# A change to a kernel

A Trainium2 kernel in Tile for eight cores. Each change is traced through the code before it is run; then its result is given, and at the end why.

## The reference

~~~python
import numpy as np
import jax
import jax.numpy as jnp
def _softmax(x, axis=-1):
    return jax.nn.softmax(x, axis=axis)
def _gelu(x):
    return jax.nn.gelu(x, approximate=True)
def _silu(x):
    return jax.nn.silu(x)
def _sigmoid(x):
    return jax.nn.sigmoid(x)
def _layernorm(x, axis=-1, eps=1e-05):
    m = jnp.mean(x, axis=axis, keepdims=True)
    v = jnp.var(x, axis=axis, keepdims=True)
    return (x - m) / jnp.sqrt(v + eps)
def _scatter_add(tgt, idx, src, axis=0):
    return tgt.at[idx].add(src)
def _segment_sum(src, seg, n):
    return jax.ops.segment_sum(src, seg, n)
kernel_name = 'mk_adj_ffn_d1_adj_r2_0ff995'
def setup_float32(seed: int=0):
    np.random.seed(seed)
    _w = jnp.asarray
    def _rec_inputs():
        import jax
        import jax.numpy as jnp
        _gk = jax.random.key(0)
        x = -0.0002928 + 1 * jax.random.normal(jax.random.fold_in(_gk, 1), (4096, 128), jnp.float32)
        _w = (1.0 + jnp.arange(4096, dtype=jnp.float32)) ** (-0.5)
        _w = _w / _w.mean()
        _pij = jnp.clip(0.00390625 * _w[:, None] * _w[None, :], 0.0, 1.0)
        _a = jax.random.uniform(jax.random.fold_in(_gk, 2), (4096, 4096)) < _pij
        _a = jnp.logical_or(_a, jnp.eye(4096, dtype=bool))
        _af = _a.astype(jnp.float32)
        _af = _af * jax.random.uniform(jax.random.fold_in(_gk, 3), (4096, 4096), jnp.float32, 0.05, 6.10351e-05)
        adj = _af
        return (x, adj)
    x, adj = _rec_inputs()
    def _L0_gnn_setup():
        import jax, jax.numpy as jnp
        import numpy as np
        N_NODES = 8192
        D_FEAT = 128
        key = jax.random.key(0)
        k1, k2, k3 = jax.random.split(key, 3)
        x = jax.random.normal(k1, (N_NODES, D_FEAT), dtype=jnp.float32)
        adj_matrix = jax.random.uniform(k2, (N_NODES, N_NODES), dtype=jnp.float32) / N_NODES
        W = jax.random.normal(k3, (D_FEAT, D_FEAT), dtype=jnp.float32) / np.sqrt(D_FEAT)
        b = jnp.zeros((D_FEAT,), dtype=jnp.float32)
        return {'x': x, 'adj_matrix': adj_matrix, 'W': W, 'b': b}
    _L0_gnn_all = _L0_gnn_setup()
    _L0_gnn_in = {k: v for k, v in _L0_gnn_all.items() if k in ('W', 'b')}
    del _L0_gnn_all
    def _L0_ffn_setup():
        import jax, jax.numpy as jnp
        import numpy as np
        D_IN, D_HID, D_OUT = (128, 256, 128)
        N_EXPERTS, TOP_K = (64, 2)
        B, S = (8, 2048)
        key = jax.random.key(0)
        ks = jax.random.split(key, 8)
        scale_in = 1.0 / np.sqrt(D_IN)
        scale_hid = 1.0 / np.sqrt(D_HID)
        return {'x': jax.random.normal(ks[0], (B, S, D_IN), dtype=jnp.float32), 'Wr': jax.random.uniform(ks[1], (D_IN, N_EXPERTS), jnp.float32, -scale_in, scale_in), 'br': jax.random.uniform(ks[2], (N_EXPERTS,), jnp.float32, -scale_in, scale_in), 'W1': jax.random.uniform(ks[3], (N_EXPERTS, D_IN, D_HID), jnp.float32, -scale_in, scale_in), 'b1': jax.random.uniform(ks[4], (N_EXPERTS, D_HID), jnp.float32, -scale_in, scale_in), 'W2': jax.random.uniform(ks[5], (N_EXPERTS, D_HID, D_OUT), jnp.float32, -scale_hid, scale_hid), 'b2': jax.random.uniform(ks[6], (N_EXPERTS, D_OUT), jnp.float32, -scale_hid, scale_hid)}
    _L0_ffn_all = _L0_ffn_setup()
    _L0_ffn_in = {k: v for k, v in _L0_ffn_all.items() if k in ('Wr', 'br', 'W1', 'b1', 'W2', 'b2')}
    del _L0_ffn_all
    return {'x': x, 'adj': adj, 'L0_gnn_W': _L0_gnn_in['W'], 'L0_gnn_b': _L0_gnn_in['b'], 'L0_ffn_Wr': _L0_ffn_in['Wr'], 'L0_ffn_br': _L0_ffn_in['br'], 'L0_ffn_W1': _L0_ffn_in['W1'], 'L0_ffn_b1': _L0_ffn_in['b1'], 'L0_ffn_W2': _L0_ffn_in['W2'], 'L0_ffn_b2': _L0_ffn_in['b2']}
def reference_float32(x, adj, L0_gnn_W, L0_gnn_b, L0_ffn_Wr, L0_ffn_br, L0_ffn_W1, L0_ffn_b1, L0_ffn_W2, L0_ffn_b2):
    import jax
    import jax.numpy as jnp
    def _L0_gnn_ref(x, adj_matrix, W, b):
        import jax, jax.numpy as jnp
        import numpy as np
        N_NODES = 8192
        D_FEAT = 128
        h = jnp.einsum('nd,ed->ne', x, W) + b
        return jnp.matmul(adj_matrix, h)
    def _L0_ffn_ref(x, Wr, br, W1, b1, W2, b2):
        import jax, jax.numpy as jnp
        import numpy as np
        D_IN, D_HID, D_OUT = (128, 256, 128)
        N_EXPERTS, TOP_K = (64, 2)
        B, S = (8, 2048)
        Bx, Sx, D = x.shape
        xf = x.reshape(-1, D)
        T = xf.shape[0]
        E = Wr.shape[1]
        logits = xf @ Wr + br
        topk_logits, topk_idx = jax.lax.top_k(logits, TOP_K)
        gates = jax.nn.softmax(topk_logits, axis=1)
        combine = jnp.zeros((T, E), xf.dtype).at[jnp.arange(T)[:, None], topk_idx].add(gates)
        out = jnp.zeros((T, W2.shape[-1]), xf.dtype)
        for e in range(E):
            h = jax.nn.relu(xf @ W1[e] + b1[e])
            y = h @ W2[e] + b2[e]
            out = out + combine[:, e:e + 1] * y
        return out.reshape(Bx, Sx, -1)
    x = x + _L0_gnn_ref(_layernorm(x, axis=-1), adj, L0_gnn_W, L0_gnn_b)
    x = x + _L0_ffn_ref(_layernorm(x, axis=-1)[None], L0_ffn_Wr, L0_ffn_br, L0_ffn_W1, L0_ffn_b1, L0_ffn_W2, L0_ffn_b2)[0]
    return x
_drawn_inputs = setup_float32
def setup_float32(seed=0):
    import zlib
    import numpy as np
    out = dict(_drawn_inputs(seed))
    spreads = {'L0_gnn_b': (0.0, 0.1)}
    factors = {'L0_ffn_b1': 3.983}
    for name, (base, spread) in spreads.items():
        noise = np.random.default_rng([zlib.crc32(name.encode()), seed]).standard_normal(out[name].shape)
        drawn = base * np.exp(spread * noise) if base else spread * noise
        out[name] = jnp.asarray(drawn.astype(out[name].dtype))
    for name, factor in factors.items():
        out[name] = (out[name] * factor).astype(out[name].dtype)
    return out
def setup_inputs():
    return {k: jnp.asarray(v).astype(jnp.bfloat16) for k, v in setup_float32(0).items()}
def reference(**inputs):
    out = reference_float32(**{k: v.astype(jnp.float32) for k, v in inputs.items()})
    return jax.tree.map(lambda v: v.astype(jnp.bfloat16), out)
~~~

## The kernel

This version passes the check below. Parts that the changes do not touch are left out, as marked.

~~~python
from contextlib import ExitStack
import numpy as np
from concourse import mybir
import concourse.bass as bass
from concourse.libnrt import CoreAddress, get_dma_mask_from_physical, logical_to_physical_core_id
C = 32
NOV = 4
BF = mybir.dt.bfloat16
F32 = mybir.dt.float32
I32 = mybir.dt.int32
U32 = mybir.dt.uint32
Alu = mybir.AluOpType
Act = mybir.ActivationFunctionType
AX = mybir.AxisListType
PE = mybir.EngineType.PE
ACT = mybir.EngineType.Activation
DVE = mybir.EngineType.DVE
POOL = mybir.EngineType.Pool
EPS = 1e-5
PAD, TAKEN = -3.0e38, 3.0e38
XCH = [(0, 4), (4, 4), (8, 8), (16, 8), (24, 8)]
LN_POOL = [6, 9, 11, 14, 17, 20, 25]
LN_DVE = [22, 23, 26, 27, 28, 29, 30, 31]
CHA = [(0, 20), (20, 12)]
CHB = [(0, 16), (16, 10), (26, 6)]
def dma_mask(arm, a, b):
    return get_dma_mask_from_physical(*(logical_to_physical_core_id(c, arm.node_id_4) for c in (a, b)))
def input_shard_spec():
    return {}
def kernel(tc, ins, outs):
# ... lines 31 to 35 left out
    with ExitStack() as es:
        cst = es.enter_context(tc.sbuf_pool(name="cst", bufs=1))
        accp = es.enter_context(tc.psum_pool(name="accp", bufs=1))
        ptp = es.enter_context(tc.psum_pool(name="ptp", bufs=2))
        def sb(name, shape, dt=F32):
            return cst.tile(shape, dt, name=name)
        Wn = sb("Wn", [128, 128], BF)
        nc.scalar.dma_start(out=Wn[:], in_=ins["L0_gnn_W"])
        WT = sb("WT", [128, 128], BF)
# ... lines 45 to 51 left out
        for k, (lo, n) in enumerate(XCH):
# ... lines 53 to 57 left out
        for h, ch in enumerate((CHA, CHB)):
            for k, (lo, n) in enumerate(ch):
                t = sb(f"at{h}{k}", [128, n, 256], BF)
                nc.sync.dma_start_transpose(out=t[:], in_=mine[h, :, lo * 128:(lo + n) * 128])
                at[h].extend(t[:, j, :] for j in range(n))
        xo = sb("xo", [128, 4, 128], BF)
        xm = x.rearrange("(s p c h) d -> c p h s d", s=2, p=128, c=8, h=2)[bass.ds(pid, 1)]
        for h in range(2):
            nc.gpsimd.dma_start(out=xo[:, 2 * h:2 * h + 2, :], in_=xm[:, :, h].rearrange("o p s d -> (o p) s d"))
        b1 = sb("b1", [128, 256], BF)
        nc.gpsimd.memset(b1[64:128, :], 0.0)
        nc.gpsimd.dma_start(out=b1[0:64, :], in_=ins["L0_ffn_b1"])
        b2 = sb("b2", [64, 128], BF)
        nc.gpsimd.dma_start(out=b2[:], in_=ins["L0_ffn_b2"])
        w1 = sb("w1", [128, 64, 256], BF)
        w2 = sb("w2", [128, 64, 256], BF)
        def load_w1(k):
            e = slice(k * 8, (k + 1) * 8)
            nc.sync.dma_start(out=w1[:, e, :], in_=ins["L0_ffn_W1"][e].rearrange("e p f -> p e f"))
        def load_w2(k, queue=nc.sync):
            e = slice(k * 8, (k + 1) * 8)
            queue.dma_start(out=w2[:, e, :],
                            in_=ins["L0_ffn_W2"][e].rearrange("e (p s) f -> p e (s f)", s=2))
        for k in range(0, 8, 2):
# ... lines 82 to 87 left out
        epsc = sb("epsc", [128, 1])
        nc.gpsimd.memset(epsc[:], EPS)
        lns = []
        for k in range(4):
            t = sb(f"ln{k}", [128, 8, 128], BF)
            nc.gpsimd.memset(t[:, :, 127:128], 1.0)
            lns.append(t)
        onesf = sb("onesf", [128, 128])
        nc.gpsimd.memset(onesf[:], 1.0)
        ones = sb("ones", [128, 128], BF)
        nc.gpsimd.tensor_copy(ones[:], onesf[:])
        ident = sb("ident", [128, 128], BF)
        nc.gpsimd.affine_select(ident[:], onesf[:], pattern=[[1, 128]], compare_op=Alu.is_equal,
                                fill=0.0, base=0, channel_multiplier=-1)
        tri = sb("tri", [128, 128], BF)
        nc.gpsimd.affine_select(tri[:], onesf[:], pattern=[[1, 128]], compare_op=Alu.is_gt,
                                fill=0.0, base=0, channel_multiplier=-1)
        io_i = sb("io_i", [128, 64], I32)
        nc.gpsimd.iota(io_i[:], pattern=[[1, 64]], base=0, channel_multiplier=0)
        iota64 = sb("iota64", [128, 64], BF)
        nc.gpsimd.tensor_copy(iota64[:], io_i[:])
        io_c = sb("io_c", [128, 1], I32)
        nc.gpsimd.iota(io_c[:], pattern=[[0, 1]], base=0, channel_multiplier=1)
        iocol = sb("iocol", [64, 1], BF)
        nc.gpsimd.tensor_copy(iocol[:], io_c[0:64])
        ic_i = sb("ic_i", [128, 4, C, 4], I32)
        nc.gpsimd.iota(ic_i[:], pattern=[[0, 4], [1, C], [0, 4]], base=1, channel_multiplier=0)
        iotac = sb("iotac", [128, 4, C, 4], BF)
        nc.gpsimd.tensor_copy(iotac[:], ic_i[:])
        iv_i = sb("iv_i", [128, C, NOV], I32)
        nc.gpsimd.iota(iv_i[:], pattern=[[1, C], [C, NOV]], base=1, channel_multiplier=0)
        iotav = sb("iotav", [128, C * NOV], BF)
        nc.gpsimd.tensor_copy(iotav[:], iv_i[:].rearrange("p c e -> p (c e)"))
        em_i = sb("em_i", [128, 2, 4], I32)
        nc.gpsimd.iota(em_i[:, 0, :], pattern=[[0, 4]], base=0, channel_multiplier=1)
        nc.gpsimd.iota(em_i[:, 1, :], pattern=[[1, 4]], base=0, channel_multiplier=0)
        emm = sb("emm", [128, 4], I32)
        nc.vector.tensor_single_scalar(emm[:], em_i[:, 0, :], 3, Alu.bitwise_and)
        emask = sb("emask", [128, 4])
        nc.vector.tensor_tensor(emask[:], emm[:], em_i[:, 1, :], Alu.is_equal)
        nc.gpsimd.memzero(every[:])
        acc = accp.tile([128, 4, 128], F32, name="acc")
        misc = accp.tile([128, 512], F32, name="misc")
        gs_ps = misc[:, 0:64].rearrange("p (g t e) -> p g t e", g=4, t=4)
        gso_ps = misc[:, 64:64 + NOV]
        cnt_ps = misc[0:64, 72:200]
        base_ps = misc[:, 200:264]
        nbr_ps = misc[:, 264:328]
        bcol_ps = misc[0:64, 328:328 + NOV]
        eb_ps = misc[0:1, 336:336 + NOV]
        rt_ps = misc[:, 344:472]
        gv_ps = misc[:, 472:472 + 4 * NOV].rearrange("p (q b) -> p q b", q=4)
        xg = accp.tile([128, 4, C, 4], F32, name="xg")
        xnh = sb("xnh", [128, 4, 128], BF)
        M = sb("M", [128, 4, 64], BF)
        G = sb("G", [128, 4, 64], BF)
        posf = sb("posf", [128, 4, 64])
        posb = sb("posb", [128, 4, 64], BF)
        P = sb("P", [128, 4, 4, 4, C, 4], BF)
        Pov = sb("Pov", [128, 2, 4, C * NOV], BF)
        gv = sb("gv", [128, 4, NOV], BF)
        PT = sb("PT", [128, 17, 4, 128], BF)
        mx = sb("mx", [128, 4, 8])
        rstd = sb("rstd2", [128, 4])
        lg = sb("lg", [128, 4, 70])
        nc.gpsimd.memset(lg[:, :, 64:70], PAD)
        lgr = sb("lgr", [128, 4, 70])
        ebase = sb("ebase", [128, 4])
        nc.gpsimd.memset(ebase[:], float(np.e))
        def build_P(g, qs):
            for q in qs:
                nc.vector.tensor_tensor(
                    P[:, g, q],
                    posb[:, q, g * 16:(g + 1) * 16].rearrange("p (t e) -> p t e", t=4).unsqueeze(2)
                    .broadcast_to([128, 4, C, 4]), iotac[:], Alu.is_equal)
        def gather(g, qs):
            for q in qs:
                nc.tensor.matmul(xg[:], xnh[:, q, :], P[:, g, q], start=(q == 0), stop=(q == 3),
                                 skip_group_check=True)
        def transposes(g, h):
            pt = ptp.tile([128, 4, 2, 128], BF, name="pt", tag="pt")
            for t in range(4):
                for r in range(2):
                    nc.tensor.transpose(pt[:, t, r, :], P[:, g, 2 * h + r, t].rearrange("p c e -> p (c e)"), ident[:])
            return g, h, pt
        def keep(g, h, pt, parts=(0, 2)):
            d = PT[:, g * 4:g * 4 + 4, 2 * h:2 * h + 2, :]
            for t in parts:
                nc.scalar.copy(d[:, t:t + 2], pt[:, t:t + 2])
        e2 = sb("e2", [128, 4])
        gg = []
        def gates_1():
            dl = sb("dl", [128, 4])
            nc.vector.tensor_tensor(dl[:], mx[:, :, 1], mx[:, :, 0], Alu.subtract)
            nc.vector.tensor_tensor(dl[:], dl[:], rstd[:], Alu.mult)
            nc.gpsimd.tensor_tensor(e2[:], ebase[:], dl[:], Alu.pow)
        def gates_2():
            den = sb("den", [128, 4])
            nc.vector.tensor_scalar(den[:], e2[:], 1.0, None, Alu.add)
            g1 = sb("g1", [128, 4])
            nc.vector.reciprocal(g1[:], den[:])
            g2 = sb("g2", [128, 4])
            nc.vector.tensor_tensor(g2[:], e2[:], g1[:], Alu.mult)
            gd = sb("gd", [128, 4])
            nc.vector.tensor_tensor(gd[:], g1[:], g2[:], Alu.subtract)
            return g2, gd
        def gates_3():
            g2, gd = gg[0]
            top = sb("top", [128, 4, 64])
            for q in range(4):
                nc.vector.tensor_scalar(top[:, q, :], lg[:, q, 0:64], mx[:, q, 0:1], gd[:, q:q + 1],
                                        Alu.is_equal, Alu.mult)
            for q in range(4):
                nc.vector.scalar_tensor_tensor(G[:, q, :], top[:, q, :], g2[:, q:q + 1], M[:, q, :],
                                               Alu.add, Alu.mult)
        nm_i = sb("nm_i", [1, 1], I32)
        eb_i = sb("eb_i", [1, NOV], I32)
        wov = sb("wov", [128, 2, NOV, 256], BF)
        ind = sb("ind", [128, NOV], BF)
        nc.gpsimd.memset(ind[64:128, :], 0.0)
        nb = sb("nb", [64, 128], BF)
        fit = sb("fit", [128, 1])
        ovt = sb("ovt", [128, 4, 64])
        ss = sb("ss", [128, 2, 4])
        def count():
            for q in range(4):
                nc.tensor.matmul(cnt_ps, M[:, q, :], ones[:], start=(q == 0), stop=(q == 3))
        def plan_blocks():
            nb_i = sb("nb_i", [64, 128], I32)
            nc.vector.tensor_scalar(nb_i[:], cnt_ps, -1.0, 0.0, Alu.add, Alu.max)
            nc.vector.tensor_single_scalar(nb_i[:], nb_i[:], 5, Alu.logical_shift_right)
            nc.vector.tensor_copy(nb[:], nb_i[:])
        def plan_bases():
            nc.tensor.matmul(base_ps, nb[:], tri[0:64, 0:64], start=True, stop=True)
            nc.tensor.matmul(nbr_ps, nb[:], ident[0:64, 0:64], start=True, stop=True)
            nc.tensor.matmul(bcol_ps, tri[0:64, 0:64], nb[:, 0:NOV], start=True, stop=True)
        def plan_owners():
            bcol = sb("bcol", [64, 2, NOV])
            nc.vector.tensor_copy(bcol[:, 0, :], bcol_ps)
            nc.vector.tensor_tensor(bcol[:, 1, :], bcol_ps, nb[:, 0:NOV], Alu.add)
            ge = sb("ge", [64, 2, NOV])
            nc.vector.tensor_tensor(ge[:], bcol[:], iota64[0:64, 0:NOV].unsqueeze(1).broadcast_to([64, 2, NOV]),
                                    Alu.is_le)
            nc.vector.tensor_tensor(ind[0:64], ge[:, 0, :], ge[:, 1, :], Alu.subtract)
        def load_owners():
            nc.tensor.matmul(eb_ps, iocol[:], ind[0:64], start=True, stop=True)
            nc.vector.tensor_copy(eb_i[:], eb_ps)
            _, ebs = nc.values_load_multi_w_load_instructions(eb_i[:], engines=[POOL], min_val=0, max_val=63)
            for k, w in enumerate(("L0_ffn_W1", "L0_ffn_W2")):
                for b in range(NOV):
                    nc.gpsimd.dma_start(out=wov[:, k, b, :],
                                        in_=ins[w][bass.ds(ebs[b], 1)].rearrange("o (p s) f -> p (o s f)", s=k + 1))
        def slots_1():
            nbr = sb("nbr", [128, 64])
            nc.vector.tensor_copy(nbr[:], nbr_ps)
            tot = sb("tot", [128, 1])
            nc.vector.tensor_reduce(tot[:], nbr[:], AX.X, Alu.add)
            mxn = sb("mxn", [128, 1])
            nc.vector.tensor_reduce(mxn[:], nbr[:], AX.X, Alu.max)
            big = sb("big", [128, 1])
            nc.vector.tensor_single_scalar(big[:], tot[:], NOV + 0.5, Alu.is_gt)
            nc.vector.tensor_tensor(nm_i[:], mxn[0:1], big[0:1], Alu.mult)
            nc.vector.tensor_scalar(fit[:], big[:], -1.0, 1.0, Alu.mult, Alu.add)
            b32 = sb("b32", [128, 64])
            nc.vector.tensor_scalar(b32[:], base_ps, float(C), float(-C), Alu.mult, Alu.add)
            nc.vector.tensor_tensor(ovt[:], posf[:], b32[:].unsqueeze(1).broadcast_to([128, 4, 64]), Alu.add)
            nc.vector.scalar_tensor_tensor(ovt[:], posf[:], C + 0.5, ovt[:], Alu.is_gt, Alu.mult)
        def slots_2():
            nc.vector.tensor_reduce(ss[:, 0, :], ovt[:], AX.X, Alu.max)
            nc.vector.tensor_reduce(ss[:, 1, :], ovt[:], AX.X, Alu.add)
            nc.vector.tensor_tensor(ss[:, 1, :], ss[:, 1, :], ss[:, 0, :], Alu.subtract)
            nc.vector.tensor_scalar(ss[:], ss[:], fit[:], None, Alu.mult)
        Po = sb("Po", [128, 4, C * NOV], BF)
        def slots_3(k, engine):
            for q in range(4):
                engine.tensor_scalar(Pov[:, k, q], iotav[:], ss[:, k, q:q + 1], None, Alu.is_equal)
        with tc.psum_pool(name="gp", bufs=1) as gp:
            YT = gp.tile([128, 4, 128], F32, name="YT")
            ZT = gp.tile([128, 512], F32, name="ZT")
            LP = gp.tile([128, 2, 4, 64], F32, name="LP")
# ... lines 268 to 294 left out
            def drain(keep):
                while len(actq) > keep:
                    dst, src, sc, bi = actq.pop(0)
                    nc.scalar.activation(dst, src, Act.Identity, bias=bi, scale=sc)
# ... lines 299 to 327 left out
            wt_ps = ptp.tile([128, 128], BF, name="wt_ps", tag="pt")
# ... lines 329 to 337 left out
            with tc.manual_schedule(engines={PE}):
                for q in range(4):
                    nc.tensor.matmul(YT[:, q, :], xo[:, q, :], ident[:], start=(q == 0), stop=False,
                                     skip_group_check=True)
            def gnn(h, lo, hi):
                for jb in range(lo, hi):
                    nc.tensor.matmul(ZT[:, h * 256:(h + 1) * 256], lns[jb // 8][:, jb % 8, :], at[h][jb],
                                     start=(jb == 0), stop=(jb == 31), skip_group_check=True)
            def x1_part(h):
# ... lines 347 to 349 left out
                nc.tensor.matmul(YT[:, q0:q0 + 2, :], WT[:], ZTs[:].rearrange("d (r p) -> d r p", r=2),
                                 start=False, stop=True, skip_group_check=True)
                for r in range(2):
                    nc.tensor.matmul(acc[:, q0 + r, :], ZTs[:, r * 128:(r + 1) * 128], WT[:], start=False, stop=False,
                                     skip_group_check=True)
                x1T = sb(f"x1T{h}", [128, 2, 128])
                nc.scalar.copy(x1T[:], YT[:, q0:q0 + 2, :])
                for r in range(2):
                    nc.tensor.matmul(lgp[:, q0 + r, :], x1T[:, r, :], Wrc[:], start=True, stop=True)
            sds = [sb(f"sd{h}", [128, 2]) for h in range(2)]
            mvs = [sb(f"mr{h}", [128, 2, 2]) for h in range(2)]
            def top_part(h):
                q0, sd, mv = 2 * h, sds[h], mvs[h]
                st = sb(f"sr{h}", [128, 2, 6])
                for r in range(2):
                    nc.vector.bn_stats(st[:, r, :], acc[:, q0 + r, :])
                for r in range(2):
                    nc.vector.bn_aggr(mv[:, r, :], st[:, r, :])
                nc.scalar.activation(sd[:], mv[:, :, 1], Act.Sqrt, bias=epsc[:])
                for r in range(2):
                    nc.vector.scalar_tensor_tensor(lg[:, q0 + r, 0:64], brb[:], sd[:, r:r + 1], lgp[:, q0 + r, :],
                                                   Alu.mult, Alu.add)
                for r in range(2):
                    nc.vector.max(mx[:, q0 + r, 0:8], lg[:, q0 + r, 0:64])
                for r in range(2):
                    nc.vector.memset(mx[:, q0 + r, 2:8], PAD)
                for r in range(2):
                    nc.vector.match_replace(out=lgr[:, q0 + r, :], in_to_replace=mx[:, q0 + r, :],
                                            in_values=lg[:, q0 + r, :], imm_value=TAKEN)
                nc.vector.tensor_tensor(M[:, q0:q0 + 2, :], lgr[:, q0:q0 + 2, 0:64], lg[:, q0:q0 + 2, 0:64],
                                        Alu.not_equal)
            def norm_part(h):
                q0, sd, mv = 2 * h, sds[h], mvs[h]
                nc.vector.reciprocal(rstd[:, q0:q0 + 2], sd[:])
                nmr = sb(f"nr{h}", [128, 2])
                nc.vector.scalar_tensor_tensor(nmr[:], mv[:, :, 0], -1.0, rstd[:, q0:q0 + 2], Alu.mult, Alu.mult)
                for r in range(2):
                    nc.scalar.activation(xnh[:, q0 + r, :], acc[:, q0 + r, :], Act.Identity, bias=nmr[:, r:r + 1],
                                         scale=rstd[:, q0 + r:q0 + r + 1])
            def place_before():
                for r in range(2):
                    nc.tensor.matmul(pos[:, 2:4, :], ones[:],
                                     M[:, r, :].unsqueeze(1).broadcast_to([128, 2, 64]),
                                     start=(r == 0), stop=False, skip_group_check=True)
            def place(h, between=lambda: None):
                q0 = 2 * h
                if h == 0:
                    nc.tensor.matmul(pos[:, 0:2, :], tri[:], M[:, 0:2, :], start=True, stop=False,
                                     skip_group_check=True)
                    nc.tensor.matmul(pos[:, 1, :], ones[:], M[:, 0, :], start=False, stop=True,
                                     skip_group_check=True)
                else:
                    nc.tensor.matmul(pos[:, 2:4, :], tri[:], M[:, 2:4, :], start=False, stop=False,
                                     skip_group_check=True)
                    nc.tensor.matmul(pos[:, 3, :], ones[:], M[:, 2, :], start=False, stop=True,
                                     skip_group_check=True)
                between()
                nc.vector.scalar_tensor_tensor(posb[:, q0:q0 + 2, :], pos[:, q0:q0 + 2, :], 1.0, M[:, q0:q0 + 2, :],
                                               Alu.add, Alu.mult)
            def place_f(h):
                q0 = 2 * h
                nc.vector.scalar_tensor_tensor(posf[:, q0:q0 + 2, :], pos[:, q0:q0 + 2, :], 1.0, M[:, q0:q0 + 2, :],
                                               Alu.add, Alu.mult)
            def busy(bank, n):
                for _ in range(n):
                    nc.tensor.matmul(bank[:], ident[:], iotac[:], start=True, stop=True, skip_group_check=True)
            with tc.manual_schedule(engines={ACT, DVE, PE}):
                busy(xg, 12)
                gnn(0, 0, 32)
                busy(xg, 2)
                x1_part(0)
                top_part(0)
                norm_part(0)
                busy(xg, 2)
                gnn(1, 0, 11)
                place(0)
# ... lines 426 to 446 left out
                gates_1()
        ms = es.enter_context(tc.sbuf_pool(name="ms", bufs=2))
        gsl = sb("gsl", [128, 17])
        def gate_slots(*gs):
            for g in gs:
                for t in range(4):
                    tt = g * 4 + t
                    for q in range(4):
                        nc.tensor.matmul(gs_ps[:, g, t, :], P[:, g, q, t].rearrange("p c e -> p (c e)"),
                                         G[:, q, tt * 4:tt * 4 + 4], start=(q == 0), stop=(q == 3))
        def gate_sums(*gs):
            g, n = gs[0], len(gs)
            gsm = ms.tile([128, 4 * n, 4], F32, name="gsm", tag=f"gsm{n}")
            nc.vector.tensor_tensor(gsm[:], gs_ps[:, g:g + n].rearrange("p g t e -> p (g t) e"),
                                    emask[:].unsqueeze(1).broadcast_to([128, 4 * n, 4]), Alu.mult)
            nc.vector.tensor_reduce(gsl[:, g * 4:(g + n) * 4], gsm[:], AX.X, Alu.add)
        def take(nt, parts=1):
            xgs = ms.tile([128, 4, C, 4], BF, name="xgs", tag="xgs")
            n = nt // parts
            for t in range(0, nt, n):
                nc.scalar.copy(xgs[:, t:t + n], xg[:, t:t + n])
            return xgs
        def up(zp, nt, xgs, sel, lhs, between=lambda: None):
            hs = []
            for s in range(2):
                z = zp.tile([128, 4, C, 4], F32, name="z", tag=f"z{s}")
                nc.tensor.matmul(z[:, 0:nt], b1[:, s::2],
                                 sel.rearrange("p (t e) -> p t e", e=4).unsqueeze(2).broadcast_to([128, nt, C, 4]),
                                 start=True, stop=False, skip_group_check=True)
                for t in range(nt):
                    for i in range(4):
                        nc.tensor.matmul(z[:, t, :, i], lhs(w1, t * 4 + i, s, True), xgs[:, t, :, i],
                                         start=False, stop=(t == nt - 1 and i == 3), skip_group_check=True)
                h = ms.tile([128, 4, C, 4], BF, name="h", tag=f"h{s}")
                if s == 0:
                    nc.scalar.activation(h[:, 0:nt], z[:, 0:nt], Act.Relu)
                    between()
                else:
                    nc.vector.tensor_scalar(h[:, 0:nt], z[:, 0:nt], 0.0, None, Alu.max)
                hs.append(h)
            return hs
        def down(zp, nt, hs, lhs, halves=False):
            yTs = ms.tile([128, 4, C * 4], BF, name="yTs", tag="yTs")
            step = nt // 2 if halves else nt
            for lo in range(0, nt, step):
                yT = zp.tile([128, 4, C, 4], F32, name="yT", tag="z0" if lo else "yT")
                for s in range(2):
                    for t in range(step):
                        for i in range(4):
                            nc.tensor.matmul(yT[:, t, :, i], lhs(w2, (lo + t) * 4 + i, s, False), hs[s][:, lo + t, :, i],
                                             start=(s == 0 and t == 0 and i == 0),
                                             stop=(s == 1 and t == step - 1 and i == 3), skip_group_check=True)
                nc.scalar.copy(yTs[:, lo:lo + step], yT[:, 0:step].rearrange("p t c e -> p t (c e)"))
            return yTs
        def turn(nt, yTs, t0, halves=False):
            ys = ms.tile([128, 4, 128], BF, name="ys", tag="ys")
            step = nt // 2 if halves else nt
            for lo in range(0, nt, step):
                yp = ptp.tile([128, 4, 128], BF, name="yp", tag="pt")
                for t in range(step):
                    nc.tensor.transpose(yp[:, t, :], yTs[:, lo + t, :], ident[:])
                nc.vector.tensor_tensor(ys[:, lo:lo + step], yp[:, 0:step],
                                        gsl[:, t0 + lo:t0 + lo + step].unsqueeze(2).broadcast_to([128, step, 128]),
                                        Alu.mult)
            return ys
        def combine(nt, ys, t0, lo=0):
            for t in range(lo, nt):
                for q in range(4):
                    nc.tensor.matmul(acc[:, q, :], PT[:, t0 + t, q, :], ys[:, t, :], start=False, stop=False,
                                     skip_group_check=True)
        def static_lhs(g):
            def f(w, i, s, strided):
                return w[:, g * 16 + i, s::2] if strided else w[:, g * 16 + i, s * 128:(s + 1) * 128]
            return f
        def b2_turn():
            gt = ptp.tile([64, 4, 128], BF, name="gt", tag="pt")
            for q in range(4):
                nc.tensor.transpose(gt[:, q, :], G[:, q, :], ident[:])
            gts = sb("gts", [64, 4, 128], BF)
            nc.scalar.copy(gts[:], gt[:])
            return gts
        def b2_add(gts):
            for q in range(4):
                nc.tensor.matmul(acc[:, q, :], gts[:, q, :], b2[:], start=False, stop=False, skip_group_check=True)
        def ov_turn():
            pt = ptp.tile([128, 4, 128], BF, name="pto", tag="pt")
            for q in range(4):
                nc.tensor.transpose(pt[:, q, :], Po[:, q, :], ident[:])
            nc.scalar.copy(PT[:, 16], pt[:])
        def gate_owners(gts):
            for q in range(4):
                nc.tensor.matmul(gv_ps[:, q], gts[:, q, :], ind[0:64, :], start=True, stop=True)
            nc.vector.tensor_copy(gv[:], gv_ps)
        def ov_gates():
            for q in range(4):
                nc.tensor.matmul(gso_ps, Po[:, q, :], gv[:, q, :], start=(q == 0), stop=(q == 3))
            gso = sb("gso", [128, 4])
            nc.vector.tensor_tensor(gso[:], gso_ps, emask[:], Alu.mult)
            nc.vector.tensor_reduce(gsl[:, 16:17], gso[:], AX.X, Alu.add)
        def ov_lhs(w, i, s, strided):
            return wov[:, 0, i, s::2] if strided else wov[:, 1, i, s * 128:(s + 1) * 128]
        def ov_gather():
            for q in range(4):
                nc.tensor.matmul(xg[:, 0].rearrange("p c e -> p (c e)"), xnh[:, q, :], Po[:, q],
                                 start=(q == 0), stop=(q == 3))
        def sel(g):
            return ident[:, g * 16:(g + 1) * 16]
        with tc.psum_pool(name="zp", bufs=1) as zp, tc.manual_schedule(engines={ACT, DVE, PE}):
            xgs = take(4, parts=2)
            keep(*p3a)
            build_P(1, (2, 3))
            plan_blocks()
            gg.append(gates_2())
            hs = up(zp, 4, xgs, sel(0), static_lhs(0))
            plan_bases()
            gather(1, range(4))
            xgs = take(4)
            p0b = transposes(0, 1)
            keep(*p0b)
            plan_owners()
            gates_3()
            build_P(2, (2, 3))
            yTs = down(zp, 4, hs, static_lhs(0))
            load_owners()
            hs = up(zp, 4, xgs, sel(1), static_lhs(1))
            p1b = transposes(1, 1)
            gate_slots(0)
            gate_sums(0)
            ys0 = turn(4, yTs, 0)
            gather(2, range(4))
            xgs = take(4)
            keep(*p1b)
            slots_1()
            yTs = down(zp, 4, hs, static_lhs(1))
            slots_2()
            slots_3(1, nc.gpsimd)
            slots_3(0, nc.vector)
            combine(4, ys0, 0)
            hs = up(zp, 4, xgs, sel(2), static_lhs(2))
            p2b = transposes(2, 1)
            keep(*p2b)
            gate_slots(1)
            gate_sums(1)
            ys1 = turn(4, yTs, 4)
            load_w2(6, nc.scalar)
            load_w2(7, nc.scalar)
            nc.vector.tensor_tensor(Po[:], Pov[:, 0], Pov[:, 1], Alu.add)
            build_P(3, (2, 3))
            yTs2 = down(zp, 4, hs, static_lhs(2))
            gts = b2_turn()
            combine(4, ys1, 4)
            ov_gather()
            xgs = take(1)
            b2_add(gts)
            ov_turn()
            gather(3, range(4))
            xgs3 = take(4)
            gate_slots(2, 3)
            gate_owners(gts)
            gate_sums(2, 3)
            hs = up(zp, 1, xgs, ind[:], ov_lhs)
            ys2 = turn(4, yTs2, 8)
            p3b = transposes(3, 1)
            keep(*p3b)
            ov_gates()
            hs3 = up(zp, 4, xgs3, sel(3), static_lhs(3))
            yTs = down(zp, 1, hs, ov_lhs)
            combine(2, ys2, 8)
            yTs3 = down(zp, 4, hs3, static_lhs(3), halves=True)
            ysv = turn(1, yTs, 16)
            combine(4, ys2, 8, 2)
            ys3 = turn(4, yTs3, 12, halves=True)
            combine(1, ysv, 16)
            combine(4, ys3, 12)
            nm = nc.values_load(nm_i[:], min_val=0, max_val=63)
        loop = tc.For_i(0, nm, 1, iteration_sync="reg_based", keep_semaphores=True)
        with loop:
            with tc.psum_pool(name="zq", bufs=1) as zp, tc.manual_schedule(engines={ACT, DVE, PE}):
                nc.vector.tensor_scalar(posf[:], posf[:], float(C), None, Alu.subtract)
                nc.vector.tensor_copy(posb[:], posf[:])
                for g in range(4):
                    build_P(g, range(4))
                    keep(*transposes(g, 0))
                    keep(*transposes(g, 1))
                    gate_slots(g)
                    gate_sums(g)
                    gather(g, range(4))
                    xgs = take(4)
                    hs = up(zp, 4, xgs, ident[:, g * 16:(g + 1) * 16], static_lhs(g))
                    yTs = down(zp, 4, hs, static_lhs(g))
                    ys = turn(4, yTs, g * 4)
                    combine(4, ys, g * 4)
        fin = sb("fin", [128, 2, 256], BF)
        nc.scalar.copy(fin[:, 0, :].rearrange("p (h d) -> p h d", h=2), acc[:, 0::2, :])
        nc.scalar.copy(fin[:, 1, :].rearrange("p (h d) -> p h d", h=2), acc[:, 1::2, :])
        with tc.collective(replica_groups=[list(range(8))], shared_outs=[every[:]], sems=2) as cc:
            for arm in tc.SwitchCoreId([mybir.EngineType.Pool]):
                rank = arm.logical % 8
                first = arm.logical - rank
                if rank == 0:
                    cc.wait_entry_barrier(synchronizes=[every[:]])
                    for h in range(2):
                        due = sum(dma_mask(arm, first + r, first).bit_count() for r in range(1, 8))
                        cc.wait_inc(cc.sems[h], due, acquire=[every[:, h]])
                else:
                    to = CoreAddress.from_physical(logical_to_physical_core_id(first, arm.node_id_4))
                    for h in range(2):
# ... lines 654 to 661 left out
~~~

## The check

Each version is built for the chip and then run in the instruction-level simulator with its race detector on. The run must end, and the outputs must be finite and agree with the reference within bounds. A version can fail by a data race, a semaphore race, a deadlock, NaN or inf, wrong values, a read of memory that it has not written, or a refusal by the build. The simulator fills memory that was never written with NaN and refuses most reads of bytes that still belong to an earlier tile. Tile gives a tile its slot at its first write; tiles of one tag take their slots in the order in which the code first writes them, while other ready work may be reordered; a deadlock over slots is found when the kernel is built.

## Change 1, to the kernel above

~~~diff
--- before.py
+++ after.py
@@ -122,7 +122,7 @@
         nc.gpsimd.iota(em_i[:, 0, :], pattern=[[0, 4]], base=0, channel_multiplier=1)
         nc.gpsimd.iota(em_i[:, 1, :], pattern=[[1, 4]], base=0, channel_multiplier=0)
         emm = sb("emm", [128, 4], I32)
-        nc.vector.tensor_single_scalar(emm[:], em_i[:, 0, :], 3, Alu.bitwise_and)
+        nc.vector.tensor_single_scalar(emm[:], em_i[:, 0, :], 5, Alu.logical_shift_right)
         emask = sb("emask", [128, 4])
         nc.vector.tensor_tensor(emask[:], emm[:], em_i[:, 1, :], Alu.is_equal)
         nc.gpsimd.memzero(every[:])
@@ -485,27 +485,18 @@
                     nc.vector.tensor_scalar(h[:, 0:nt], z[:, 0:nt], 0.0, None, Alu.max)
                 hs.append(h)
             return hs
-        def down(zp, nt, hs, lhs, halves=False):
-            yTs = ms.tile([128, 4, C * 4], BF, name="yTs", tag="yTs")
-            step = nt // 2 if halves else nt
-            for lo in range(0, nt, step):
-                yT = zp.tile([128, 4, C, 4], F32, name="yT", tag="z0" if lo else "yT")
-                for s in range(2):
-                    for t in range(step):
-                        for i in range(4):
-                            nc.tensor.matmul(yT[:, t, :, i], lhs(w2, (lo + t) * 4 + i, s, False), hs[s][:, lo + t, :, i],
-                                             start=(s == 0 and t == 0 and i == 0),
-                                             stop=(s == 1 and t == step - 1 and i == 3), skip_group_check=True)
-                nc.scalar.copy(yTs[:, lo:lo + step], yT[:, 0:step].rearrange("p t c e -> p t (c e)"))
-            return yTs
-        def turn(nt, yTs, t0, halves=False):
+        def down(zp, nt, hs, lhs, t0, halves=False):
             ys = ms.tile([128, 4, 128], BF, name="ys", tag="ys")
             step = nt // 2 if halves else nt
             for lo in range(0, nt, step):
-                yp = ptp.tile([128, 4, 128], BF, name="yp", tag="pt")
+                y = zp.tile([128, 4, 128], F32, name="y", tag="z0" if lo else "y")
                 for t in range(step):
-                    nc.tensor.transpose(yp[:, t, :], yTs[:, lo + t, :], ident[:])
-                nc.vector.tensor_tensor(ys[:, lo:lo + step], yp[:, 0:step],
+                    for s in range(2):
+                        for i in range(4):
+                            nc.tensor.matmul(y[32 * i:32 * (i + 1), t, :], hs[s][:, lo + t, :, i],
+                                             lhs(w2, (lo + t) * 4 + i, s, False), start=(s == 0 and t == 0),
+                                             stop=(s == 1 and t == step - 1), skip_group_check=True)
+                nc.vector.tensor_tensor(ys[:, lo:lo + step], y[:, 0:step],
                                         gsl[:, t0 + lo:t0 + lo + step].unsqueeze(2).broadcast_to([128, step, 128]),
                                         Alu.mult)
             return ys
@@ -566,18 +557,19 @@
             plan_owners()
             gates_3()
             build_P(2, (2, 3))
-            yTs = down(zp, 4, hs, static_lhs(0))
+            gate_slots(0)
+            gate_sums(0)
+            ys0 = down(zp, 4, hs, static_lhs(0), 0)
             load_owners()
             hs = up(zp, 4, xgs, sel(1), static_lhs(1))
             p1b = transposes(1, 1)
-            gate_slots(0)
-            gate_sums(0)
-            ys0 = turn(4, yTs, 0)
             gather(2, range(4))
             xgs = take(4)
             keep(*p1b)
             slots_1()
-            yTs = down(zp, 4, hs, static_lhs(1))
+            gate_slots(1)
+            gate_sums(1)
+            ys1 = down(zp, 4, hs, static_lhs(1), 4)
             slots_2()
             slots_3(1, nc.gpsimd)
             slots_3(0, nc.vector)
@@ -585,37 +577,32 @@
             hs = up(zp, 4, xgs, sel(2), static_lhs(2))
             p2b = transposes(2, 1)
             keep(*p2b)
-            gate_slots(1)
-            gate_sums(1)
-            ys1 = turn(4, yTs, 4)
             load_w2(6, nc.scalar)
             load_w2(7, nc.scalar)
+            gate_slots(2)
+            gate_sums(2)
+            combine(4, ys1, 4)
+            ys2 = down(zp, 4, hs, static_lhs(2), 8)
             nc.vector.tensor_tensor(Po[:], Pov[:, 0], Pov[:, 1], Alu.add)
             build_P(3, (2, 3))
-            yTs2 = down(zp, 4, hs, static_lhs(2))
             gts = b2_turn()
-            combine(4, ys1, 4)
             ov_gather()
             xgs = take(1)
             b2_add(gts)
             ov_turn()
             gather(3, range(4))
             xgs3 = take(4)
-            gate_slots(2, 3)
+            gate_slots(3)
             gate_owners(gts)
-            gate_sums(2, 3)
+            gate_sums(3)
             hs = up(zp, 1, xgs, ind[:], ov_lhs)
-            ys2 = turn(4, yTs2, 8)
             p3b = transposes(3, 1)
             keep(*p3b)
             ov_gates()
             hs3 = up(zp, 4, xgs3, sel(3), static_lhs(3))
-            yTs = down(zp, 1, hs, ov_lhs)
-            combine(2, ys2, 8)
-            yTs3 = down(zp, 4, hs3, static_lhs(3), halves=True)
-            ysv = turn(1, yTs, 16)
-            combine(4, ys2, 8, 2)
-            ys3 = turn(4, yTs3, 12, halves=True)
+            ysv = down(zp, 1, hs, ov_lhs, 16)
+            combine(4, ys2, 8)
+            ys3 = down(zp, 4, hs3, static_lhs(3), 12, halves=True)
             combine(1, ysv, 16)
             combine(4, ys3, 12)
             nm = nc.values_load(nm_i[:], min_val=0, max_val=63)
@@ -633,8 +620,7 @@
                     gather(g, range(4))
                     xgs = take(4)
                     hs = up(zp, 4, xgs, ident[:, g * 16:(g + 1) * 16], static_lhs(g))
-                    yTs = down(zp, 4, hs, static_lhs(g))
-                    ys = turn(4, yTs, g * 4)
+                    ys = down(zp, 4, hs, static_lhs(g), g * 4)
                     combine(4, ys, g * 4)
         fin = sb("fin", [128, 2, 256], BF)
         nc.scalar.copy(fin[:, 0, :].rearrange("p (h d) -> p h d", h=2), acc[:, 0::2, :])
~~~

### Trace

1. Hunks in order.
   - `emm` becomes `p >> 5` where it was `p & 3`; this feeds `emask` [128, 4].
   - `down`/`turn` merge. The tags `yTs` (SBUF) and `yT` (PSUM) go. A PSUM tile `y` [128, 4, 128] F32 takes tag "y", or "z0" for the second half. The matmul operands swap, and the output goes to partition slices `32*i:32*(i+1)`. `ys` is written by the vector engine straight from `y`.
   - The main sequence: `gate_slots`/`gate_sums` for groups 0 to 2 move ahead of each `down`, group 3 is summed alone, `combine(4, ys1, 4)` moves up, and `turn` calls vanish.
   - The loop body has the same merge.

2. Is the new matmul legal? `hs[s][:, lo + t, :, i]` is stationary: 128 contraction rows by 32 columns, step 4. `lhs(w2, ...)` is moving, [128, 128]. The product is 32 slots by 128 features, and `y[32 * i:32 * (i + 1), t, :]` is [32, 128]. Output starts are 0, 32, 64 and 96, which the Trainium skill's TensorE page allows as column-tile positions. Both operands are BF in SBUF and the output is fp32 in PSUM. Four tiles of 128 fp32 make 2048 bytes, exactly one bank. Contraction order: hidden half `s` uses partitions p for feature 2p+s in `up`, through `s::2`, and `w2` is loaded as `(p s) f -> p e (s f)`, so `s * 128:(s + 1) * 128` picks the same row 2p+s. The product is right.

3. Do the start flags hurt? `start=(s == 0 and t == 0)` fires once for each i.
   - t=0, s=0: i=0 clears quadrant 0 of the bank, i=1 quadrant 1, and so on to i=3.
   - t=0, s=1 adds.
   - t=1, s=0 has no start; its columns 128:256 have clear bits, so it overwrites, and s=1 adds.
   - t=3 repeats this.

   The Trainium skill's PSUM page gives clearing per bank and per written 32-partition quadrant, so one i cannot clear another's bits. All four quadrants are written for each t, so the vector read of `y[:, 0:step]` finds no unwritten element. Closed.

4. Do different column tiles in one bank collide? The contraction spans all 128 rows, so there are no separate row tiles; the PSUM page allows different column tiles in one bank at once. The later vector read is a tile dependency that Tile synchronises.

5. PSUM space: `acc`, `misc`, `xg` take three banks, `ptp` two, `zp` tags z0, z1 and y three. That is eight, as before with yT. In the last `down`, lo=2 uses tag "z0": the previous holder is the z of `hs3`, released by its Relu on the scalar engine, queued earlier. The first half's "y" slot was held by the overflow's `y`, freed by its vector multiply. No cycle.

6. Slots of `ys`, two of them: ys0, ys1, ys2, ysv, ys3. ys2 needs ys0 released, and `combine(4, ys0, 0)` stands before. ysv needs ys1 released, and `combine(4, ys1, 4)` is now before `down(..., 8)`. ys3 needs ys2 released, and `combine(4, ys2, 8)` is on the tensor queue ahead of ys3's matmuls. Each release depends only on earlier work.

7. Are the moved gate sums fed? `gate_slots(0)` follows `gates_3()`, which writes `G`. Group 1 follows `build_P(1, (2, 3))`, group 2 follows `build_P(2, (2, 3))`, group 3 follows `build_P(3, (2, 3))`. The builds for q 0 and 1 are not among the printed main calls; those lines are left out, and the diff leaves them alone. Each `gs_ps` group finishes within four matmuls, and its start clears bits in `misc`, not data; no accumulation is open there. `gsl[:, 16:17]` is written by `ov_gates` before `ysv`. Closed.

8. What row order does `y` have? Expert i of tile t, slot c, lands on partition 32*i + c, so the order is (e c). The old path had `yT[:, t, :, i]` read as `"p t c e -> p t (c e)"` and transposed, giving partition 4*c + e.

   Question: do the consumers of `ys` follow? `combine` uses `PT[:, t0 + t, q, :]` as stationary and `ys[:, t, :]` as moving, contracting over the 128 partitions. `PT` comes from `nc.tensor.transpose(pt[:, t, r, :], P[:, g, 2 * h + r, t].rearrange("p c e -> p (c e)"), ident[:])`. `P` keeps shape `[128, 4, 4, 4, C, 4]`, so PT row 4*c + e means slot c of expert e. Neither line is in the diff.

   Numbers: partition 33 of `ys` is expert 1, slot 1. PT row 33 is slot 8 (33 // 4), expert 1 (33 % 4). Partition 5: ys has expert 0, slot 5; PT has slot 1, expert 1. Partition 127: ys has expert 3, slot 31, and PT the same. Partition 0 also agrees. Most others do not, so rows go to tokens they were not computed for.

9. Does `emask` compensate? `gate_slots` also contracts with `"p c e -> p (c e)"`, so row p of `gs_ps` holds gates of the token in slot p >> 2 of expert p & 3. The new mask selects column p >> 5. For p=5 it picks expert 0's gate for expert 1's token in slot 1. With top two of 64 experts chosen, that gate is usually zero. So `gsl` is mostly zero or an unrelated gate, and the multiply uses it.

10. The overflow path: `iv_i` has pattern `[[1, C], [C, NOV]]`, so `Po` columns are also (c e), while `ov_gates` uses the new mask and `ysv` has (e c) rows. The same mismatch. The loop body reuses the same functions.

11. Size: the expert contribution to `acc` is replaced by mostly zero plus misplaced rows. With W1 rows of 128 terms bounded by about 0.088 and W2 of 256 bounded by 0.0625, a y element is a few tenths, beside values of order one. Nearly every token's contribution is altered, and every value stays finite.

12. Weighing: operands, banks, start flags, slots and first writes all close. `P`, `PT`, `gate_slots` and `Po` still index slots as (c e), whereas `y` and `emask` now use (e c). That mismatch is certain on every schedule and raises nothing earlier, so the run should end with finite outputs that disagree with the reference.

Verdict before the run: it gives wrong values (chance of passing: 3 in 100).

### Result

The version gave wrong values.

~~~text
AssertionError: relative error 1.707224e-01 > 2e-2
assert 0.17072240591345708 < 0.02
~~~

## Why change 1 failed

Another version passed the same check. Against the failing version (the hunks that bear on the fault; 2 others are left out):

~~~diff
--- before.py
+++ after.py
@@ -110,14 +110,14 @@
         nc.gpsimd.iota(io_c[:], pattern=[[0, 1]], base=0, channel_multiplier=1)
         iocol = sb("iocol", [64, 1], BF)
         nc.gpsimd.tensor_copy(iocol[:], io_c[0:64])
-        ic_i = sb("ic_i", [128, 4, C, 4], I32)
-        nc.gpsimd.iota(ic_i[:], pattern=[[0, 4], [1, C], [0, 4]], base=1, channel_multiplier=0)
-        iotac = sb("iotac", [128, 4, C, 4], BF)
+        ic_i = sb("ic_i", [128, 4, 4, C], I32)
+        nc.gpsimd.iota(ic_i[:], pattern=[[0, 4], [0, 4], [1, C]], base=1, channel_multiplier=0)
+        iotac = sb("iotac", [128, 4, 4, C], BF)
         nc.gpsimd.tensor_copy(iotac[:], ic_i[:])
-        iv_i = sb("iv_i", [128, C, NOV], I32)
-        nc.gpsimd.iota(iv_i[:], pattern=[[1, C], [C, NOV]], base=1, channel_multiplier=0)
+        iv_i = sb("iv_i", [128, C * NOV], I32)
+        nc.gpsimd.iota(iv_i[:], pattern=[[1, C * NOV]], base=1, channel_multiplier=0)
         iotav = sb("iotav", [128, C * NOV], BF)
-        nc.gpsimd.tensor_copy(iotav[:], iv_i[:].rearrange("p c e -> p (c e)"))
+        nc.gpsimd.tensor_copy(iotav[:], iv_i[:])
         em_i = sb("em_i", [128, 2, 4], I32)
         nc.gpsimd.iota(em_i[:, 0, :], pattern=[[0, 4]], base=0, channel_multiplier=1)
         nc.gpsimd.iota(em_i[:, 1, :], pattern=[[1, 4]], base=0, channel_multiplier=0)
@@ -137,13 +137,13 @@
         eb_ps = misc[0:1, 336:336 + NOV]
         rt_ps = misc[:, 344:472]
         gv_ps = misc[:, 472:472 + 4 * NOV].rearrange("p (q b) -> p q b", q=4)
-        xg = accp.tile([128, 4, C, 4], F32, name="xg")
+        xg = accp.tile([128, 4, 4, C], F32, name="xg")
         xnh = sb("xnh", [128, 4, 128], BF)
         M = sb("M", [128, 4, 64], BF)
         G = sb("G", [128, 4, 64], BF)
         posf = sb("posf", [128, 4, 64])
-        posb = sb("posb", [128, 4, 64], BF)
-        P = sb("P", [128, 4, 4, 4, C, 4], BF)
+        posb = sb("posb", [128, 4, 64, 2], BF)
+        P = sb("P", [128, 4, 4, 4, 4, C], BF)
         Pov = sb("Pov", [128, 2, 4, C * NOV], BF)
         gv = sb("gv", [128, 4, NOV], BF)
         PT = sb("PT", [128, 17, 4, 128], BF)
@@ -157,9 +157,9 @@
         def build_P(g, qs):
             for q in qs:
                 nc.vector.tensor_tensor(
-                    P[:, g, q],
-                    posb[:, q, g * 16:(g + 1) * 16].rearrange("p (t e) -> p t e", t=4).unsqueeze(2)
-                    .broadcast_to([128, 4, C, 4]), iotac[:], Alu.is_equal)
+                    P[:, g, q].rearrange("p t e (c two) -> p (t e) c two", two=2),
+                    posb[:, q, g * 16:(g + 1) * 16].unsqueeze(2).broadcast_to([128, 16, C // 2, 2]),
+                    iotac[:].rearrange("p t e (c two) -> p (t e) c two", two=2), Alu.is_equal)
         def gather(g, qs):
             for q in qs:
                 nc.tensor.matmul(xg[:], xnh[:, q, :], P[:, g, q], start=(q == 0), stop=(q == 3),
@@ -168,7 +168,7 @@
             pt = ptp.tile([128, 4, 2, 128], BF, name="pt", tag="pt")
             for t in range(4):
                 for r in range(2):
-                    nc.tensor.transpose(pt[:, t, r, :], P[:, g, 2 * h + r, t].rearrange("p c e -> p (c e)"), ident[:])
+                    nc.tensor.transpose(pt[:, t, r, :], P[:, g, 2 * h + r, t].rearrange("p e c -> p (e c)"), ident[:])
             return g, h, pt
         def keep(g, h, pt, parts=(0, 2)):
             d = PT[:, g * 4:g * 4 + 4, 2 * h:2 * h + 2, :]
@@ -452,7 +454,7 @@
                 for t in range(4):
                     tt = g * 4 + t
                     for q in range(4):
-                        nc.tensor.matmul(gs_ps[:, g, t, :], P[:, g, q, t].rearrange("p c e -> p (c e)"),
+                        nc.tensor.matmul(gs_ps[:, g, t, :], P[:, g, q, t].rearrange("p e c -> p (e c)"),
                                          G[:, q, tt * 4:tt * 4 + 4], start=(q == 0), stop=(q == 3))
         def gate_sums(*gs):
             g, n = gs[0], len(gs)
@@ -461,7 +463,7 @@
                                     emask[:].unsqueeze(1).broadcast_to([128, 4 * n, 4]), Alu.mult)
             nc.vector.tensor_reduce(gsl[:, g * 4:(g + n) * 4], gsm[:], AX.X, Alu.add)
         def take(nt, parts=1):
-            xgs = ms.tile([128, 4, C, 4], BF, name="xgs", tag="xgs")
+            xgs = ms.tile([128, 4, 4, C], BF, name="xgs", tag="xgs")
             n = nt // parts
             for t in range(0, nt, n):
                 nc.scalar.copy(xgs[:, t:t + n], xg[:, t:t + n])
@@ -469,15 +471,15 @@
         def up(zp, nt, xgs, sel, lhs, between=lambda: None):
             hs = []
             for s in range(2):
-                z = zp.tile([128, 4, C, 4], F32, name="z", tag=f"z{s}")
+                z = zp.tile([128, 4, 4, C], F32, name="z", tag=f"z{s}")
                 nc.tensor.matmul(z[:, 0:nt], b1[:, s::2],
-                                 sel.rearrange("p (t e) -> p t e", e=4).unsqueeze(2).broadcast_to([128, nt, C, 4]),
+                                 sel.rearrange("p (t e) -> p t e", e=4).unsqueeze(3).broadcast_to([128, nt, 4, C]),
                                  start=True, stop=False, skip_group_check=True)
                 for t in range(nt):
                     for i in range(4):
-                        nc.tensor.matmul(z[:, t, :, i], lhs(w1, t * 4 + i, s, True), xgs[:, t, :, i],
+                        nc.tensor.matmul(z[:, t, i], lhs(w1, t * 4 + i, s, True), xgs[:, t, i],
                                          start=False, stop=(t == nt - 1 and i == 3), skip_group_check=True)
-                h = ms.tile([128, 4, C, 4], BF, name="h", tag=f"h{s}")
+                h = ms.tile([128, 4, 4, C], BF, name="h", tag=f"h{s}")
                 if s == 0:
                     nc.scalar.activation(h[:, 0:nt], z[:, 0:nt], Act.Relu)
                     between()
@@ -493,7 +495,7 @@
                 for t in range(step):
                     for s in range(2):
                         for i in range(4):
-                            nc.tensor.matmul(y[32 * i:32 * (i + 1), t, :], hs[s][:, lo + t, :, i],
+                            nc.tensor.matmul(y[32 * i:32 * (i + 1), t, :], hs[s][:, lo + t, i],
                                              lhs(w2, (lo + t) * 4 + i, s, False), start=(s == 0 and t == 0),
                                              stop=(s == 1 and t == step - 1), skip_group_check=True)
                 nc.vector.tensor_tensor(ys[:, lo:lo + step], y[:, 0:step],
@@ -538,7 +540,7 @@
             return wov[:, 0, i, s::2] if strided else wov[:, 1, i, s * 128:(s + 1) * 128]
         def ov_gather():
             for q in range(4):
-                nc.tensor.matmul(xg[:, 0].rearrange("p c e -> p (c e)"), xnh[:, q, :], Po[:, q],
+                nc.tensor.matmul(xg[:, 0].rearrange("p e c -> p (e c)"), xnh[:, q, :], Po[:, q],
                                  start=(q == 0), stop=(q == 3))
         def sel(g):
             return ident[:, g * 16:(g + 1) * 16]
~~~

The message reports only finite values off by 0.1707 against a bound of 0.02; the code supplies the cause. The new `down` writes `y[32 * i:32 * (i + 1), t, :]`, so row p of `ys` holds expert p >> 5, slot p & 31. `P` stays `[128, 4, 4, 4, C, 4]`, and both `transposes` and `gate_slots` flatten it as `"p c e -> p (c e)"`, so row p of `PT` and `gs_ps` means slot p >> 2, expert p & 3. `combine` contracts the two over p. Equality needs 4c + e = 32e + c, that is 3c = 31e, which holds only at p = 0 and p = 127. The new `emask` also picks column p >> 5 from gate rows laid out for p & 3; the columns coincide on 32 of 128 rows. `iv_i` with `pattern=[[1, C], [C, NOV]]` gives the overflow columns the same old order.

The rule is that both operands of a contraction must number its rows alike. The repair puts expert before slot in `iotac`, `P`, `xg`, `xgs`, `z`, `h` and all three `"p e c -> p (e c)"` flattenings, and makes `iv_i` count straight through. That cures the arithmetic. The unchanged lines were safe in the original kernel because `yTs` and `p & 3` used (c e) too. A chip would compute the same wrong sums (not run).

The trace in hindsight. The forecast was right. Step 8 decided it, by comparing row 33 of `ys` (expert 1, slot 1) with row 33 of `PT` (slot 8, expert 1); step 9 carried the mismatch to the gates and step 10 to the overflow. Step 11's estimate of a few tenths beside values of order one fits the reported 0.1707. Step 7 rested partly on left-out lines for the builds of q 0 and 1. The result settles that the build accepted the operands and the slots and that the run reached the comparison. The passing version keeps `y`, its start flags and the new `emask`, so the doubts closed in steps 2 to 6 caused no failure there either.

To carry over. When a change reorders the partition rows of a matmul's result, write the row index as a formula and compare it with that of every other operand contracted or masked over those rows, here `PT`, `gs_ps` and `Po`.
